# DLRM tower kernel: the first unit's gather indices, and the store-and-reload of the last subtile's Gram pairs

A Trainium2 kernel in raw Bass, reviewed for correctness before it was run.

## The reference

~~~python
import numpy as np
import jax
import jax.numpy as jnp
def _softmax(x, axis=-1):
    return jax.nn.softmax(x, axis=axis)
def _gelu(x):
    return jax.nn.gelu(x, approximate=True)
def _silu(x):
    return jax.nn.silu(x)
def _sigmoid(x):
    return jax.nn.sigmoid(x)
def _layernorm(x, axis=-1, eps=1e-05):
    m = jnp.mean(x, axis=axis, keepdims=True)
    v = jnp.var(x, axis=axis, keepdims=True)
    return (x - m) / jnp.sqrt(v + eps)
def _scatter_add(tgt, idx, src, axis=0):
    return tgt.at[idx].add(src)
def _segment_sum(src, seg, n):
    return jax.ops.segment_sum(src, seg, n)
kernel_name = 'mk_dlrm_tower_d1_rec_r8_f8644c'
def setup_inputs(seed: int=0):
    np.random.seed(seed)
    _w = jnp.asarray
    def _rec_inputs():
        import jax
        import jax.numpy as jnp
        _tk = jax.random.key(seed)
        ids = jnp.stack([jax.random.randint(jax.random.fold_in(_tk, 200 + f), (2048,), 0, v, jnp.int32) for f, v in enumerate([1000, 12500, 12500, 12500, 12500, 1000, 1250, 125000, 1250, 1000, 1000, 1000, 12500, 1000, 1250, 1250, 1250, 1000, 1000, 1000, 12500, 1250, 1000, 12500, 1250, 1000])], axis=1)
        tbl_0 = 0.05 * jax.random.normal(jax.random.fold_in(_tk, 500 + 0), (1000, 128), jnp.float32)
        tbl_1 = 0.05 * jax.random.normal(jax.random.fold_in(_tk, 500 + 1), (12500, 128), jnp.float32)
        tbl_2 = 0.05 * jax.random.normal(jax.random.fold_in(_tk, 500 + 2), (12500, 128), jnp.float32)
        tbl_3 = 0.05 * jax.random.normal(jax.random.fold_in(_tk, 500 + 3), (12500, 128), jnp.float32)
        tbl_4 = 0.05 * jax.random.normal(jax.random.fold_in(_tk, 500 + 4), (12500, 128), jnp.float32)
        tbl_5 = 0.05 * jax.random.normal(jax.random.fold_in(_tk, 500 + 5), (1000, 128), jnp.float32)
        tbl_6 = 0.05 * jax.random.normal(jax.random.fold_in(_tk, 500 + 6), (1250, 128), jnp.float32)
        tbl_7 = 0.05 * jax.random.normal(jax.random.fold_in(_tk, 500 + 7), (125000, 128), jnp.float32)
        tbl_8 = 0.05 * jax.random.normal(jax.random.fold_in(_tk, 500 + 8), (1250, 128), jnp.float32)
        tbl_9 = 0.05 * jax.random.normal(jax.random.fold_in(_tk, 500 + 9), (1000, 128), jnp.float32)
        tbl_10 = 0.05 * jax.random.normal(jax.random.fold_in(_tk, 500 + 10), (1000, 128), jnp.float32)
        tbl_11 = 0.05 * jax.random.normal(jax.random.fold_in(_tk, 500 + 11), (1000, 128), jnp.float32)
        tbl_12 = 0.05 * jax.random.normal(jax.random.fold_in(_tk, 500 + 12), (12500, 128), jnp.float32)
        tbl_13 = 0.05 * jax.random.normal(jax.random.fold_in(_tk, 500 + 13), (1000, 128), jnp.float32)
        tbl_14 = 0.05 * jax.random.normal(jax.random.fold_in(_tk, 500 + 14), (1250, 128), jnp.float32)
        tbl_15 = 0.05 * jax.random.normal(jax.random.fold_in(_tk, 500 + 15), (1250, 128), jnp.float32)
        tbl_16 = 0.05 * jax.random.normal(jax.random.fold_in(_tk, 500 + 16), (1250, 128), jnp.float32)
        tbl_17 = 0.05 * jax.random.normal(jax.random.fold_in(_tk, 500 + 17), (1000, 128), jnp.float32)
        tbl_18 = 0.05 * jax.random.normal(jax.random.fold_in(_tk, 500 + 18), (1000, 128), jnp.float32)
        tbl_19 = 0.05 * jax.random.normal(jax.random.fold_in(_tk, 500 + 19), (1000, 128), jnp.float32)
        tbl_20 = 0.05 * jax.random.normal(jax.random.fold_in(_tk, 500 + 20), (12500, 128), jnp.float32)
        tbl_21 = 0.05 * jax.random.normal(jax.random.fold_in(_tk, 500 + 21), (1250, 128), jnp.float32)
        tbl_22 = 0.05 * jax.random.normal(jax.random.fold_in(_tk, 500 + 22), (1000, 128), jnp.float32)
        tbl_23 = 0.05 * jax.random.normal(jax.random.fold_in(_tk, 500 + 23), (12500, 128), jnp.float32)
        tbl_24 = 0.05 * jax.random.normal(jax.random.fold_in(_tk, 500 + 24), (1250, 128), jnp.float32)
        tbl_25 = 0.05 * jax.random.normal(jax.random.fold_in(_tk, 500 + 25), (1000, 128), jnp.float32)
        _rk = jax.random.fold_in(_tk, 7)
        r_dense_features = -0.000520686 + 1.00062 * jax.random.normal(jax.random.fold_in(_rk, 101), (2048, 128), jnp.float32)
        W_top1 = 0.0405887 * jax.random.normal(jax.random.fold_in(_tk, 801), (607, 512), jnp.float32)
        W_top2 = 0.0441942 * jax.random.normal(jax.random.fold_in(_tk, 802), (512, 256), jnp.float32)
        W_top3 = 0.0625 * jax.random.normal(jax.random.fold_in(_tk, 803), (256, 1), jnp.float32)
        b_top1 = jnp.zeros((512,), jnp.float32)
        b_top2 = jnp.zeros((256,), jnp.float32)
        return (r_dense_features, ids, tbl_0, tbl_1, tbl_2, tbl_3, tbl_4, tbl_5, tbl_6, tbl_7, tbl_8, tbl_9, tbl_10, tbl_11, tbl_12, tbl_13, tbl_14, tbl_15, tbl_16, tbl_17, tbl_18, tbl_19, tbl_20, tbl_21, tbl_22, tbl_23, tbl_24, tbl_25, W_top1, b_top1, W_top2, b_top2, W_top3)
    r_dense_features, ids, tbl_0, tbl_1, tbl_2, tbl_3, tbl_4, tbl_5, tbl_6, tbl_7, tbl_8, tbl_9, tbl_10, tbl_11, tbl_12, tbl_13, tbl_14, tbl_15, tbl_16, tbl_17, tbl_18, tbl_19, tbl_20, tbl_21, tbl_22, tbl_23, tbl_24, tbl_25, W_top1, b_top1, W_top2, b_top2, W_top3 = _rec_inputs()
    def _L0_rec_setup():
        import jax, jax.numpy as jnp
        import numpy as np
        F = 26
        N = F + 1
        _TRIU_I, _TRIU_J = np.triu_indices(N, k=1)
        key = jax.random.key(seed)
        k1, k2 = jax.random.split(key)
        B, D = (2048, 128)
        dense_features = jax.random.normal(k1, (B, D), dtype=jnp.float32)
        sparse_features = jax.random.normal(k2, (B, F, D), dtype=jnp.float32)
        return {'dense_features': dense_features, 'sparse_features': sparse_features}
    _L0_rec_all = _L0_rec_setup()
    _L0_rec_in = {k: v for k, v in _L0_rec_all.items() if k in ()}
    del _L0_rec_all
    return {'r_dense_features': r_dense_features, 'ids': ids, 'tbl_0': tbl_0, 'tbl_1': tbl_1, 'tbl_2': tbl_2, 'tbl_3': tbl_3, 'tbl_4': tbl_4, 'tbl_5': tbl_5, 'tbl_6': tbl_6, 'tbl_7': tbl_7, 'tbl_8': tbl_8, 'tbl_9': tbl_9, 'tbl_10': tbl_10, 'tbl_11': tbl_11, 'tbl_12': tbl_12, 'tbl_13': tbl_13, 'tbl_14': tbl_14, 'tbl_15': tbl_15, 'tbl_16': tbl_16, 'tbl_17': tbl_17, 'tbl_18': tbl_18, 'tbl_19': tbl_19, 'tbl_20': tbl_20, 'tbl_21': tbl_21, 'tbl_22': tbl_22, 'tbl_23': tbl_23, 'tbl_24': tbl_24, 'tbl_25': tbl_25, 'W_top1': W_top1, 'b_top1': b_top1, 'W_top2': W_top2, 'b_top2': b_top2, 'W_top3': W_top3}
def reference(r_dense_features, ids, tbl_0, tbl_1, tbl_2, tbl_3, tbl_4, tbl_5, tbl_6, tbl_7, tbl_8, tbl_9, tbl_10, tbl_11, tbl_12, tbl_13, tbl_14, tbl_15, tbl_16, tbl_17, tbl_18, tbl_19, tbl_20, tbl_21, tbl_22, tbl_23, tbl_24, tbl_25, W_top1, b_top1, W_top2, b_top2, W_top3):
    import jax
    import jax.numpy as jnp
    def _L0_rec_ref(dense_features, sparse_features):
        import jax, jax.numpy as jnp
        import numpy as np
        F = 26
        N = F + 1
        _TRIU_I, _TRIU_J = np.triu_indices(N, k=1)
        combined = jnp.concatenate([dense_features[:, None, :], sparse_features], axis=1)
        interactions = jnp.einsum('bnd,bmd->bnm', combined, combined)
        interactions_flat = interactions[:, _TRIU_I, _TRIU_J]
        return jnp.concatenate([dense_features, interactions_flat], axis=1)
    e = jnp.stack([tbl_0[ids[:, 0]], tbl_1[ids[:, 1]], tbl_2[ids[:, 2]], tbl_3[ids[:, 3]], tbl_4[ids[:, 4]], tbl_5[ids[:, 5]], tbl_6[ids[:, 6]], tbl_7[ids[:, 7]], tbl_8[ids[:, 8]], tbl_9[ids[:, 9]], tbl_10[ids[:, 10]], tbl_11[ids[:, 11]], tbl_12[ids[:, 12]], tbl_13[ids[:, 13]], tbl_14[ids[:, 14]], tbl_15[ids[:, 15]], tbl_16[ids[:, 16]], tbl_17[ids[:, 17]], tbl_18[ids[:, 18]], tbl_19[ids[:, 19]], tbl_20[ids[:, 20]], tbl_21[ids[:, 21]], tbl_22[ids[:, 22]], tbl_23[ids[:, 23]], tbl_24[ids[:, 24]], tbl_25[ids[:, 25]]], axis=1)
    z = _L0_rec_ref(r_dense_features, e)
    z = z.reshape(z.shape[0], -1)
    h = jnp.concatenate([z, r_dense_features], axis=1)
    h = jnp.maximum(h @ W_top1 + b_top1, 0.0)
    h = jnp.maximum(h @ W_top2 + b_top2, 0.0)
    y = h @ W_top3
    return y
_drawn_inputs = setup_inputs
def setup_inputs(seed=0):
    import zlib
    import numpy as np
    out = dict(_drawn_inputs(seed))
    spreads = {'b_top1': (0.0, 0.1), 'b_top2': (0.0, 0.1)}
    factors = {}
    for name, (base, spread) in spreads.items():
        noise = np.random.default_rng([zlib.crc32(name.encode()), seed]).standard_normal(out[name].shape)
        drawn = base * np.exp(spread * noise) if base else spread * noise
        out[name] = jnp.asarray(drawn.astype(out[name].dtype))
    for name, factor in factors.items():
        out[name] = (out[name] * factor).astype(out[name].dtype)
    return out
~~~

## The kernel before

This version passed the check below.

~~~python
from contextlib import ExitStack
import concourse.bass as bass
from concourse import mybir
F32 = mybir.dt.float32
F32R = mybir.dt.float32r
I32 = mybir.dt.int32
U32 = mybir.dt.uint32
ALU = mybir.AluOpType
ACT = mybir.ActivationFunctionType
P = 128
SUB = 128
UNIT = 2 * SUB
HOT = (0, 5, 9, 10, 11, 13, 17)
NTAB = 26
NF = NTAB + 1
COLD = tuple(t for t in range(NTAB) if t not in HOT)
ORDER = tuple(1 + t for t in COLD) + (0,) + tuple(1 + t for t in HOT)
NCOLD, NHOT = len(COLD), len(HOT)
NPAIR = NF * (NF - 1) // 2
ZCH = 3
ZP = NPAIR // ZCH
CIRCLE = (NF - 1) // 2
ZN = NF // ZCH
WIDE = NF + CIRCLE
PB = 4
BATCHES = [list(range(k, min(k + PB, NCOLD))) for k in range(0, NCOLD, PB)]
NB = len(BATCHES)
DENSE = NCOLD
SLOT = 32
MROWS = 3 * SLOT + NF
QUADS = SUB // 4
GQ = 8
GB = QUADS // GQ
AHEAD = 2
STEP = ("G4 G5 G6 T0 G7 L2 T1 L3 L4 T2 L5 L6 T3 H0 H1 D0 T4 I0 H2 H3 T5 "
        "G0 G1 T6 H4 G2 T7 H5 G3 T8 A0 T9 I1 A1 H6").split()
VECTOR_STEP = "L2 G4 G5 L3 G6 G7 L4 L5 L6 A0 G0 A1 G1 G2 W0 G3".split()
FIRST = ("S0 S1 S2 L0 S3 L1 S4 L2 S5 L3 T0 S6 T1 L4 T2 L5 T3 D0 T4 I0 L6 T5 G0 G1 T6 G2 G3 T7 A0 T8 A1 T9 I1").split()
STORES = ((0, CIRCLE + 1, 1, NF, 1),
          (CIRCLE + 1, NF, CIRCLE + 2, NF, CIRCLE + 2),
          (CIRCLE + 1, NF, NF, WIDE, 0))
def pair_rows():
    at, k = {}, P
    for a in range(NF):
        for b in range(a + 1, NF):
            at[a, b] = k
            k += 1
    pairs = [(ORDER[n], ORDER[(n + d) % NF]) for n in range(NF) for d in range(1, CIRCLE + 1)]
    return [at[min(p), max(p)] for p in pairs]
def reached(eng, semaphore, value):
    if not isinstance(value, int) or value > 0:
        eng.wait_ge(semaphore, value)
def items(kinds, step=STEP):
    return [(x[0], int(x[1:])) for x in step if x[0] in kinds]
def sum_items(kinds, step=STEP):
    n, out = 0, []
    for kind, k in items(kinds, step):
        out.append((kind, k, n))
        n += kind in "LHA"
    return out
def settle(eng, passed):
    eng.sem_inc(passed, 1)
def dlrm(nc, dense_by_dim, ids, ids_by_table, tables, W1, b1, W2, b2, W3, out):
    D, B = dense_by_dim.shape
    H1, H2 = W2.shape
    O1, O2 = H1 // P, H2 // P
    NU = B // UNIT
    NSUM = O1 + O2 + 1
    assert O2 == 2 and O1 <= 4
    for kind, start, count in (("T", 0, 2 * NB), ("A", 0, AHEAD), ("L", AHEAD, NHOT - AHEAD), ("H", 0, NSUM)):
        assert items(kind) == [(kind, start + k) for k in range(count)]
    assert STEP.index("A0") > STEP.index(f"H{NSUM - 2}")
    assert items("G") == [("G", (GB + k) % (2 * GB)) for k in range(2 * GB)]
    CH = {t: -(-tables[t].shape[0] // P) for t in HOT}
    assert len(set(CH.values())) == 1
    NCH = CH[HOT[0]]
    TP = tables[HOT[0]].shape[0] // NCH
    assert TP * NCH == tables[HOT[0]].shape[0] and D == P
    HC = NCH // 2
    PIECES = 2 * NHOT
    scratch = nc.dram_tensor("gram_scratch", [2, NF * (WIDE + 1) + 1, SUB], F32, kind="Internal").ap()
    blocks = [scratch[a, 0:NF * WIDE, :].rearrange("(n w) s -> n w s", w=WIDE) for a in range(2)]
    with ExitStack() as ctx:
        def sb(name, shape, dt=F32):
            return ctx.enter_context(nc.sbuf_tensor(name, shape, dt))
        def ps(name, shape, dt=F32):
            return ctx.enter_context(nc.psum_tensor(name, shape, dt))
        def sem(name):
            return ctx.enter_context(nc.semaphore(name))
        ident = sb("ident", [P, P])
        row_number = sb("row_number", [P, NCH])
        w1 = sb("w1", [P, 1 + ZCH, H1])
        w2 = sb("w2", [P, O1, H2])
        w3 = sb("w3", [P, O2])
        ones = sb("ones", [P, 1])
        bias1 = sb("bias1", [P, O1])
        bias2 = sb("bias2", [P, O2])
        hot_hi = sb("hot_hi", [P, NHOT, NCH, D], F32R)
        hot_lo = sb("hot_lo", [P, NHOT, NCH, D], F32R)
        all_ids = sb("all_ids", [P, 2 * NU, NTAB], I32)
        ids_now = sb("ids_now", [P, 2, NTAB], I32)
        rows = sb("rows", [P, 2, NCOLD, D])
        hot_ids = sb("hot_ids", [P, NHOT, UNIT], I32)
        onehot = sb("onehot", [P, 2, 2, HC, UNIT], F32R)
        feats = sb("feats", [P, 4, SUB, SLOT])
        gram = sb("gram", [P, NF, SUB])
        z = sb("z", [P, ZCH, UNIT])
        dense_t = sb("dense_t", [P, 2, UNIT])
        h1 = sb("h1", [P, O1, UNIT])
        h2 = sb("h2", [P, O2, UNIT])
        weighed = sb("weighed", [P, UNIT])
        y = sb("y", [P, 2 * NU])
        w1_tail = h1[:, :, :].rearrange("p c n -> p (c n)")[:, 0:H1]
        turned = ps("turned", [P, 2, PB, P])
        sums = ps("sums", [P, 2, 2 * UNIT])
        quads = ps("quads", [P, 2, GQ, P])
        last_sums = [quads[:, h // 2, h % 2 * GQ // 2, :] for h in range(O1)]
        ident_zero, ident_ready, rownum_ready = sem("ident_zero"), sem("ident_ready"), sem("rownum_ready")
        pad_ready = sem("pad_ready")
        w_loaded = sem("w_loaded")
        w1_merged = sem("w1_merged")
        staged = [sem(f"staged{t}") for t in range(NHOT)]
        hi_ready, hot_ready = sem("hi_ready"), sem("hot_ready")
        sp_passed, pool_passed = sem("sp_passed"), sem("pool_passed")
        ids_loaded, ids_ready = sem("ids_loaded"), sem("ids_ready")
        dense_loaded = sem("dense_loaded")
        rows_loaded = [[sem(f"rows_loaded{a}_{k}") for k in range(NB)] for a in range(2)]
        hot_ids_loaded = sem("hot_ids_loaded")
        turned_ready, turned_taken = sem("turned_ready"), sem("turned_taken")
        onehot_ready, onehot_used = sem("onehot_ready"), sem("onehot_used")
        sum_ready, sum_taken = sem("sum_ready"), sem("sum_taken")
        weighed_part, weighed_ready = sem("weighed_part"), sem("weighed_ready")
        quads_ready, quads_taken_v, quads_taken_s = sem("quads_ready"), sem("quads_taken_v"), sem("quads_taken_s")
        gram_stored = sem("gram_stored")
        z_loaded = [sem("z_loaded0"), sem("z_loaded1")]
        last_z_loaded = [sem(f"last_z_loaded{c}") for c in range(ZCH)]
        out_stored = sem("out_stored")
        def stage(t):
            per_buffer = SUB * SLOT // (NCH * D)
            at = t % per_buffer * NCH * D
            return feats[0:TP, 2 + t // per_buffer, :, :].rearrange("p s f -> p (s f)")[:, at:at + NCH * D]
        def sums_before(u):
            fewer = AHEAD if isinstance(u, int) and u == NU - 1 else 0
            return NHOT + AHEAD + (NHOT + NSUM) * u - fewer
        def sum_done(u, kind, k):
            return sums_before(u) + next(n for a, b, n in sum_items("LHA") if (a, b) == (kind, k)) + 1
        def features(q, first, count):
            return feats[:, q, :, first:first + count].rearrange("p s f -> p f s")
        block = ctx.enter_context(nc.Block())
        @block.sync
        def _(sp):
            def load_hot_ids(u):
                reached(sp, onehot_ready, PIECES * u)
                settle(sp, sp_passed)
                sp.dma_start(hot_ids[0:TP, :, :],
                             ids_by_table[0:NHOT, bass.ds(u * UNIT, UNIT)].unsqueeze(0).to_broadcast([TP, NHOT, UNIT])
                             ).then_inc(hot_ids_loaded, 16)
            def load_dense(u, par):
                sp.dma_start(dense_t[:, par, :], dense_by_dim[:, bass.ds(u * UNIT, UNIT)]).then_inc(dense_loaded, 16)
            def store_and_load(u, a, last=False):
                sp.wait_ge(quads_taken_v, 2 * GB * u + (a + 1) * GB)
                sp.wait_ge(quads_taken_s, 2 * GB * u + (a + 1) * GB)
                settle(sp, sp_passed)
                for n0, n1, w0, w1_, m0 in STORES:
                    sp.dma_start(blocks[a][n0:n1, w0:w1_, :], gram[n0:n1, m0:m0 + w1_ - w0, :]
                                 ).then_inc(gram_stored, 16)
                sp.wait_ge(gram_stored, 16 * len(STORES) * (2 * u + a + 1))
                settle(sp, sp_passed)
                for c in range(ZCH):
                    at = c * ZN * (WIDE + 1) + 1
                    pairs = scratch[a, at:at + ZN * (WIDE + 1), :].rearrange("(n w) s -> n w s", n=ZN)
                    sp.dma_start(z[0:ZP, c, a * SUB:(a + 1) * SUB], pairs[:, 0:CIRCLE, :]
                                 ).then_inc(last_z_loaded[c] if last else z_loaded[a], 16)
            def step(u, par, last=False):
                store_and_load(u, 1)
                load_dense(u + 1, 1 - par)
                if not last:
                    load_hot_ids(u + 2)
                sp.wait_ge(sum_ready, sum_done(u, "H", O1 - 1))
                store_and_load(u + 1, 0)
            sp.dma_start(all_ids[:, :, :], ids.rearrange("(t p) f -> p t f", p=P)).then_inc(ids_loaded, 16)
            load_hot_ids(0)
            load_dense(0, 0)
            for t in range(NHOT):
                sp.dma_start(stage(t), tables[HOT[t]].rearrange("(p c) d -> p (c d)", c=NCH)).then_inc(staged[t], 16)
            sp.dma_start(w1[:, 0, :], W1[0:P, :]).then_inc(w_loaded, 16)
            sp.dma_start(w1_tail[:, :], W1[P + NPAIR:2 * P + NPAIR, :]).then_inc(w_loaded, 16)
            sp.dma_start(w1[0:ZP, 1:1 + ZCH, :], W1[P:P + NPAIR, :].rearrange("(c p) n -> p c n", p=ZP)
                         ).then_inc(w_loaded, 16)
            sp.dma_start(w2[:, :, :], W2.rearrange("(c p) n -> p c n", p=P)).then_inc(w_loaded, 16)
            sp.dma_start(w3[:, :], W3).then_inc(w_loaded, 16)
            sp.dma_start(bias1[:, :], b1).then_inc(w_loaded, 16)
            sp.dma_start(bias2[:, :], b2).then_inc(w_loaded, 16)
            load_hot_ids(1)
            store_and_load(0, 0)
            step(0, 0)
            with sp.Fori(0, NU // 2 - 2) as i:
                step(2 * i + 1, 1)
                step(2 * i + 2, 0)
            step(NU - 3, 1)
            step(NU - 2, 0, last=True)
            store_and_load(NU - 1, 1, last=True)
            sp.wait_ge(sum_taken, sums_before(NU - 1) + 2 * NSUM)
            sp.dma_start(out, y[:, :]).then_inc(out_stored, 16)
            sp.wait_ge(out_stored, 16)
        @block.gpsimd
        def _(pool):
            nc.gpsimd.memset(ident[:, :], 0.0).then_inc(ident_zero, 1)
            pool.wait_ge(ident_zero, 1)
            nc.gpsimd.affine_select(out=ident[:, :], in_=ident[:, :], compare_op=ALU.not_equal, fill=1.0, base=0,
                                    pattern=[[-1, P]], channel_multiplier=1).then_inc(ident_ready, 1)
            nc.gpsimd.iota(row_number[:, :], pattern=[[1, NCH]], base=0, channel_multiplier=NCH,
                           allow_small_or_imprecise_dtypes=True).then_inc(rownum_ready, 1)
            def step(u):
                for a in range(2):
                    pool.wait_ge(ids_ready, 2 * u + a + 1)
                    settle(pool, pool_passed)
                    for k, batch in enumerate(BATCHES):
                        for f in batch:
                            nc.gpsimd.indirect_dma_start(
                                out=rows[:, a, f, :], out_offset=None, in_=tables[COLD[f]],
                                in_offset=bass.IndirectOffsetOnAxis(
                                    ap=ids_now[:, a, COLD[f]:COLD[f] + 1].bitcast(U32), axis=0),
                            ).then_inc(rows_loaded[a][k], 16)
            step(0)
            with pool.Fori(1, NU) as u:
                step(u)
        @block.tensor
        def _(pe):
            def transposes(u, k):
                a, b = k // NB, k % NB
                pe.wait_ge(rows_loaded[a][b], 16 * len(BATCHES[b]) * (u + 1))
                reached(pe, turned_taken, 2 * NB * u + k - 1)
                for n, f in enumerate(BATCHES[b]):
                    last = nc.tensor.transpose(turned[:, k % 2, n, :], rows[:, a, f, :], ident[:, :])
                last.then_inc(turned_ready, 1)
            def lookup(u, par, t, n, bank):
                reached(pe, sum_taken, n - 1)
                for c2 in range(2):
                    pe.wait_ge(onehot_ready, PIECES * u + 2 * t + c2 + 1)
                    for c in range(HC):
                        chunk = c2 * HC + c
                        pick = onehot[0:TP, (NHOT * par + t) % 2, c2, c, :]
                        nc.tensor.matmul(sums[:, bank, 0:UNIT], hot_hi[0:TP, t, chunk, :], pick,
                                         start=(chunk == 0), stop=False)
                        last = nc.tensor.matmul(sums[:, bank, 0:UNIT], hot_lo[0:TP, t, chunk, :], pick,
                                                start=False, stop=(chunk == NCH - 1))
                    last.then_inc(sum_ready if c2 else onehot_used, 1)
            def products(u, par, b):
                q = 2 * par + b // GB
                if b == 0:
                    pe.wait_ge(sum_taken, NHOT if isinstance(u, int) and u == 0 else sum_done(u - 1, "L", NHOT - 1))
                if b % GB == 0:
                    pe.wait_ge(turned_taken, 2 * NB * u + (b // GB + 1) * NB)
                reached(pe, quads_taken_v, 2 * GB * u + b - 1)
                reached(pe, quads_taken_s, 2 * GB * u + b - 1)
                for g in range(GQ):
                    s = 4 * (b % GB * GQ + g)
                    four = feats[:, q, s:s + 4, :]
                    rows_of = four.rearrange("p s f -> p (s f)")[:, 0:MROWS]
                    last = nc.tensor.matmul(quads[0:MROWS, b % 2, g, 0:4 * NF], rows_of,
                                            four[:, :, 0:NF], start=True, stop=True)
                last.then_inc(quads_ready, 1)
            def layer_sum(u, par, h, before, n, bank, subtiles=(0, 1)):
                cols = slice(subtiles[0] * SUB, (subtiles[-1] + 1) * SUB)
                width = len(subtiles) * SUB
                pe.wait_ge(sum_taken, n - 1)
                if h < O1:
                    units = slice(h * P, (h + 1) * P)
                    terms = [(w1[:, 0, units], dense_t[:, par, cols])]
                    terms += [(w1[0:ZP, 1 + c, units], z[0:ZP, c, cols]) for c in range(ZCH)]
                elif h < O1 + O2:
                    terms = [(w2[:, c, (h - O1) * P:(h - O1 + 1) * P], h1[:, c, cols]) for c in range(O1)]
                else:
                    pe.wait_ge(weighed_ready, u + subtiles[0] + 1)
                    for a in subtiles:
                        last = nc.tensor.matmul(sums[:, bank, a:a + 1], weighed[:, a * SUB:(a + 1) * SUB], ones[:, :],
                                                start=True, stop=True)
                    last.then_inc(sum_ready, 1)
                    return
                for k, (lhs, rhs) in enumerate(terms):
                    if h == 0 and k == 1:
                        for a in subtiles:
                            pe.wait_ge(z_loaded[a], 16 * ZCH * (u + 1))
                    if h == O1 and k == O1 - 1:
                        pe.wait_ge(sum_taken, before)
                    last = nc.tensor.matmul(sums[:, bank, 0:width], lhs, rhs,
                                            start=(k == 0), stop=(k == len(terms) - 1))
                last.then_inc(sum_ready, 1)
            def step(u, par, last=False):
                for kind, k, n in sum_items("TLGH" if last else "TLGHA"):
                    bank = (sums_before(par) + n) % 2
                    if kind == "T":
                        transposes(u + 1, k)
                    elif kind == "L":
                        lookup(u + 1, 1 - par, k, sums_before(u) + n, bank)
                    elif kind == "A":
                        lookup(u + 2, par, k, sums_before(u) + n, bank)
                    elif kind == "G":
                        products(u if k >= GB else u + 1, par if k >= GB else 1 - par, k)
                    else:
                        layer_sum(u, par, k, sum_done(u, "H", k - 1) if k else 0, sums_before(u) + n, bank)
            pe.wait_ge(rownum_ready, 1)
            pe.wait_ge(ident_ready, 1)
            for kind, k, n in sum_items("TLGA", FIRST):
                if kind == "T":
                    transposes(0, k)
                elif kind == "L":
                    pe.wait_ge(hot_ready, k + 1)
                    lookup(0, 0, k, n, n % 2)
                elif kind == "A":
                    lookup(1, 1, k, n, n % 2)
                else:
                    if k == 0:
                        pe.wait_ge(pad_ready, 1)
                    products(0, 0, k)
            pe.wait_ge(pad_ready, 2)
            pe.wait_ge(w_loaded, 16 * 7)
            pe.wait_ge(w1_merged, 1)
            step(0, 0)
            with pe.Fori(0, NU // 2 - 2) as i:
                step(2 * i + 1, 1)
                step(2 * i + 2, 0)
            step(NU - 3, 1)
            step(NU - 2, 0, last=True)
            for k in range(GB, 2 * GB):
                products(NU - 1, 1, k)
            for h in range(NSUM):
                n = sums_before(NU - 1) + h
                if h == NSUM - 1:
                    pe.wait_ge(quads_taken_v, 2 * GB * NU)
                    pe.wait_ge(quads_taken_s, 2 * GB * NU)
                    for k in range(O1):
                        nc.tensor.matmul(last_sums[k], w1[:, 0, k * P:(k + 1) * P], dense_t[:, 1, SUB:UNIT],
                                         start=True, stop=False)
                layer_sum(NU - 1, 1, h, n, n, n % 2, (0,))
            for c in range(ZCH):
                pe.wait_ge(last_z_loaded[c], 16)
                for k in range(O1):
                    last = nc.tensor.matmul(last_sums[k], w1[0:ZP, 1 + c, k * P:(k + 1) * P], z[0:ZP, c, SUB:UNIT],
                                            start=False, stop=(c == ZCH - 1))
                    if c == ZCH - 1:
                        last.then_inc(sum_ready, 1)
            for h in range(O1, NSUM - 1):
                n = sums_before(NU - 1) + NSUM + h
                layer_sum(NU - 1, 1, h, n, n, n % 2, (1,))
            n = sums_before(NU - 1) + 2 * NSUM - 1
            for c in range(O2):
                pe.wait_ge(sum_taken, n - 1 + c)
                last = nc.tensor.matmul(sums[:, n % 2, 1:2], h2[:, c, SUB:UNIT], w3[:, c:c + 1],
                                        start=(c == 0), stop=(c == O2 - 1))
            last.then_inc(sum_ready, 1)
        def take_quads(eng, copy, taken, samples, u, b):
            eng.wait_ge(quads_ready, 2 * GB * u + b + 1)
            if b % GB == 0:
                reached(eng, gram_stored, 16 * len(STORES) * (2 * u + b // GB))
            for s in samples:
                block_s = quads[32 * s:32 * s + NF, b % 2, :, s * NF:(s + 1) * NF]
                at = 4 * (b % GB) * GQ + s
                last = copy(gram[0:NF, :, at:at + 4 * GQ - s:4], block_s.rearrange("p g m -> p m g"))
            last.then_inc(taken, 1)
        @block.vector
        def _(dve):
            nc.vector.memset(ones[:, :], 1.0)
            nc.vector.memset(feats[:, 0:2, :, NF:SLOT], 0.0).then_inc(pad_ready, 1)
            def make_onehot(u, par, t):
                if t == 0:
                    dve.wait_ge(hot_ids_loaded, 16 * u + 16)
                for c2 in range(2):
                    if c2 == 0:
                        reached(dve, onehot_used, NHOT * u + t - 1)
                    elif t >= 2:
                        reached(dve, sum_ready, lookup_done(u, t - 2))
                    elif not isinstance(u, int) or u > 0:
                        reached(dve, sum_ready, lookup_done(u - 1, NHOT - 2 + t))
                    for c in range(HC):
                        chunk = c2 * HC + c
                        last = nc.vector.tensor_scalar(onehot[0:TP, (NHOT * par + t) % 2, c2, c, :],
                                                       hot_ids[0:TP, t, :], row_number[0:TP, chunk:chunk + 1], None,
                                                       ALU.is_equal)
                    last.then_inc(onehot_ready, 1)
            def lookup_done(u, t):
                if isinstance(u, int) and u == 0:
                    return t + 1
                if t >= AHEAD:
                    return sum_done(u - 1, "L", t)
                return NHOT + t + 1 if isinstance(u, int) and u == 1 else sum_done(u - 2, "A", t)
            def weigh(weighings, sums_made, subtiles=(0, 1)):
                cols = slice(subtiles[0] * SUB, (subtiles[-1] + 1) * SUB)
                dve.wait_ge(sum_taken, sums_made)
                nc.vector.tensor_scalar(weighed[:, cols], h2[:, 0, cols], w3[:, 0:1], None, ALU.mult
                                        ).then_inc(weighed_part, 1)
                dve.wait_ge(weighed_part, weighings + 1)
                nc.vector.scalar_tensor_tensor(weighed[:, cols], h2[:, 1, cols], w3[:, 1:2], weighed[:, cols],
                                               ALU.mult, ALU.add).then_inc(weighed_ready, 1)
            def take(u, k):
                take_quads(dve, nc.vector.tensor_copy, quads_taken_v, (0, 1), u, k)
            def step(u, par, last=False):
                for kind, k in items("LGW" if last else "LGWA", VECTOR_STEP):
                    if kind == "L":
                        make_onehot(u + 1, 1 - par, k)
                    elif kind == "A":
                        make_onehot(u + 2, par, k)
                    elif kind == "W":
                        weigh(u, sum_done(u, "H", O1 + O2 - 1))
                    else:
                        take(u if k >= GB else u + 1, k)
            dve.wait_ge(rownum_ready, 1)
            for t in range(NHOT):
                dve.wait_ge(hi_ready, t + 1)
                nc.vector.tensor_tensor(hot_lo[0:TP, t, :, :].rearrange("p c d -> p (c d)"), stage(t),
                                        hot_hi[0:TP, t, :, :].rearrange("p c d -> p (c d)").bitcast(F32),
                                        ALU.subtract).then_inc(hot_ready, 1)
                make_onehot(0, 0, t)
            take(0, 0)
            make_onehot(1, 1, 0)
            take(0, 1)
            take(0, 2)
            make_onehot(1, 1, 1)
            take(0, 3)
            dve.wait_ge(w_loaded, 16 * 7)
            nc.vector.tensor_tensor(w1[:, 0, :], w1[:, 0, :], w1_tail, ALU.add).then_inc(w1_merged, 1)
            step(0, 0)
            with dve.Fori(0, NU // 2 - 2) as i:
                step(2 * i + 1, 1)
                step(2 * i + 2, 0)
            step(NU - 3, 1)
            step(NU - 2, 0, last=True)
            for k in range(GB, 2 * GB):
                take(NU - 1, k)
            weigh(NU - 1, sums_before(NU - 1) + O1 + O2, (0,))
        @block.scalar
        def _(act):
            def take_turned(u, par, k):
                a, batch = k // NB, BATCHES[k % NB]
                act.wait_ge(turned_ready, 2 * NB * u + k + 1)
                nc.scalar.activation(features(2 * par + a, batch[0], len(batch)), turned[:, k % 2, 0:len(batch), :],
                                     ACT.Copy).then_inc(turned_taken, 1)
            def place_ids(u, a):
                nc.scalar.activation(ids_now[:, a, :], all_ids[:, bass.ds(2 * u + a, 1), :].squeeze(1), ACT.Copy
                                     ).then_inc(ids_ready, 1)
            def place_dense(u, par):
                act.wait_ge(dense_loaded, 16 * u + 16)
                nc.scalar.activation(feats[:, 2 * par:2 * par + 2, :, DENSE],
                                     dense_t[:, par, :].rearrange("p (a s) -> p a s", a=2), ACT.Copy)
            def take_lookup(par, t, n, bank):
                act.wait_ge(sum_ready, n + 1)
                nc.scalar.activation(feats[:, 2 * par:2 * par + 2, :, 1 + NCOLD + t],
                                     sums[:, bank, 0:UNIT].rearrange("p (a s) -> p a s", a=2), ACT.Copy
                                     ).then_inc(sum_taken, 1)
            def take_layer(u, h, n, bank, subtiles=(0, 1), last=False):
                cols = slice(subtiles[0] * SUB, (subtiles[-1] + 1) * SUB)
                width = len(subtiles) * SUB
                act.wait_ge(sum_ready, n + 1)
                if h < O1:
                    o, bias = h1[:, h, cols], bias1[:, h:h + 1]
                elif h < O1 + O2:
                    o, bias = h2[:, h - O1, cols], bias2[:, h - O1:h - O1 + 1]
                else:
                    nc.scalar.activation(y[:, bass.ds(2 * u + subtiles[0], len(subtiles))],
                                         sums[:, bank, subtiles[0]:subtiles[-1] + 1], ACT.Copy).then_inc(sum_taken, 1)
                    return
                made = last_sums[h] if last and h < O1 else sums[:, bank, 0:width]
                nc.scalar.activation(o, made, ACT.Relu, bias=bias).then_inc(sum_taken, 1)
            def take(u, k):
                take_quads(act, lambda o, i: nc.scalar.activation(o, i, ACT.Copy), quads_taken_s, (2, 3), u, k)
            def step(u, par, last=False):
                for kind, k, n in sum_items("TLGHD" if last else "TLGHDIA"):
                    bank = (sums_before(par) + n) % 2
                    if kind == "T":
                        take_turned(u + 1, 1 - par, k)
                    elif kind == "D":
                        place_dense(u + 1, 1 - par)
                    elif kind == "I":
                        place_ids(u + 2, k)
                    elif kind == "L":
                        take_lookup(1 - par, k, sums_before(u) + n, bank)
                    elif kind == "A":
                        take_lookup(par, k, sums_before(u) + n, bank)
                    elif kind == "G":
                        take(u if k >= GB else u + 1, k)
                    else:
                        take_layer(u, k, sums_before(u) + n, bank)
            act.wait_ge(ids_loaded, 16)
            for a in range(2):
                place_ids(0, a)
            for kind, k, n in sum_items("STLGDAI", FIRST):
                if kind == "S":
                    act.wait_ge(staged[k], 16)
                    nc.scalar.activation(hot_hi[0:TP, k, :, :].rearrange("p c d -> p (c d)"), stage(k), ACT.Copy
                                         ).then_inc(hi_ready, 1)
                elif kind == "T":
                    take_turned(0, 0, k)
                elif kind == "D":
                    place_dense(0, 0)
                elif kind == "I":
                    place_ids(1, k)
                elif kind == "L":
                    take_lookup(0, k, n, n % 2)
                elif kind == "A":
                    act.wait_ge(hot_ready, NHOT)
                    take_lookup(1, k, n, n % 2)
                    if k == 0:
                        act.wait_ge(pad_ready, 1)
                        nc.scalar.activation(feats[:, 2:4, :, NF:SLOT], feats[:, 0:2, :, NF:SLOT], ACT.Copy
                                             ).then_inc(pad_ready, 1)
                else:
                    take(0, k)
            act.wait_ge(w_loaded, 16 * 7)
            act.wait_ge(w1_merged, 1)
            step(0, 0)
            with act.Fori(0, NU // 2 - 2) as i:
                step(2 * i + 1, 1)
                step(2 * i + 2, 0)
            step(NU - 3, 1)
            step(NU - 2, 0, last=True)
            for k in range(GB, 2 * GB):
                take(NU - 1, k)
            for a in range(2):
                for h in range(NSUM):
                    n = sums_before(NU - 1) + a * NSUM + h
                    take_layer(NU - 1, h, n, n % 2, (a,), last=(a == 1))
def kernel(**inputs):
    import numpy as np
    import concourse.bacc as bacc
    from concourse.bass_utils import run_bass_kernel_spmd as run
    nc = bacc.Bacc("TRN2", target_bir_lowering=False, num_devices=1)
    arrays = {}
    def given(name, a):
        a = np.ascontiguousarray(a)
        arrays[name] = a
        return nc.dram_tensor(name, a.shape, mybir.dt.from_np(a.dtype), kind="ExternalInput").ap()
    B = inputs["r_dense_features"].shape[0]
    dense_by_dim = given("dense_by_dim", np.asarray(inputs["r_dense_features"]).T)
    ids = given("ids", inputs["ids"])
    ids_by_table = given("ids_by_table", np.asarray(inputs["ids"]).T[list(HOT)])
    tables = [given(f"table{t}", inputs[f"tbl_{t}"]) for t in range(NTAB)]
    W1 = np.asarray(inputs["W_top1"])
    order = list(range(P)) + pair_rows() + list(range(P + NPAIR, 2 * P + NPAIR))
    W1 = given("W1", W1[order])
    W2 = given("W2", inputs["W_top2"])
    b1, b2, W3 = (given(n, np.asarray(inputs[n]).reshape(-1, P).T) for n in ("b_top1", "b_top2", "W_top3"))
    out = nc.dram_tensor("out", [P, B // P], F32, kind="ExternalOutput").ap()
    dlrm(nc, dense_by_dim, ids, ids_by_table, tables, W1, b1, W2, b2, W3, out)
    return run(nc, [arrays], core_ids=[0]).results[0]["out"].T.reshape(B, 1)
~~~

## The change

The change shortens the two ends of the pipeline. At the start, GpSimd gathers the first unit's cold embedding rows straight from `all_ids`, so it no longer waits for ScalarE to copy those ids into `ids_now`. At the end, the first Gram store of the last subtile gets its own semaphore, so the first third of the pair rows can be reloaded while the other two stores are still in flight. An assert ties that third to the rows the first store covers.

~~~diff
--- before.py
+++ after.py
@@ -66,8 +66,9 @@
     O1, O2 = H1 // P, H2 // P
     NU = B // UNIT
     NSUM = O1 + O2 + 1
     assert O2 == 2 and O1 <= 4
+    assert ZN <= STORES[0][1]
     for kind, start, count in (("T", 0, 2 * NB), ("A", 0, AHEAD), ("L", AHEAD, NHOT - AHEAD), ("H", 0, NSUM)):
         assert items(kind) == [(kind, start + k) for k in range(count)]
     assert STEP.index("A0") > STEP.index(f"H{NSUM - 2}")
     assert items("G") == [("G", (GB + k) % (2 * GB)) for k in range(2 * GB)]
@@ -131,8 +132,9 @@
         sum_ready, sum_taken = sem("sum_ready"), sem("sum_taken")
         weighed_part, weighed_ready = sem("weighed_part"), sem("weighed_ready")
         quads_ready, quads_taken_v, quads_taken_s = sem("quads_ready"), sem("quads_taken_v"), sem("quads_taken_s")
         gram_stored = sem("gram_stored")
+        last_rows_stored = sem("last_rows_stored")
         z_loaded = [sem("z_loaded0"), sem("z_loaded1")]
         last_z_loaded = [sem(f"last_z_loaded{c}") for c in range(ZCH)]
         out_stored = sem("out_stored")
         def stage(t):
@@ -156,22 +158,28 @@
                              ids_by_table[0:NHOT, bass.ds(u * UNIT, UNIT)].unsqueeze(0).to_broadcast([TP, NHOT, UNIT])
                              ).then_inc(hot_ids_loaded, 16)
             def load_dense(u, par):
                 sp.dma_start(dense_t[:, par, :], dense_by_dim[:, bass.ds(u * UNIT, UNIT)]).then_inc(dense_loaded, 16)
+            def load_pairs(a, c, loaded):
+                at = c * ZN * (WIDE + 1) + 1
+                pairs = scratch[a, at:at + ZN * (WIDE + 1), :].rearrange("(n w) s -> n w s", n=ZN)
+                sp.dma_start(z[0:ZP, c, a * SUB:(a + 1) * SUB], pairs[:, 0:CIRCLE, :]).then_inc(loaded, 16)
             def store_and_load(u, a, last=False):
                 sp.wait_ge(quads_taken_v, 2 * GB * u + (a + 1) * GB)
                 sp.wait_ge(quads_taken_s, 2 * GB * u + (a + 1) * GB)
                 settle(sp, sp_passed)
-                for n0, n1, w0, w1_, m0 in STORES:
+                for k, (n0, n1, w0, w1_, m0) in enumerate(STORES):
                     sp.dma_start(blocks[a][n0:n1, w0:w1_, :], gram[n0:n1, m0:m0 + w1_ - w0, :]
-                                 ).then_inc(gram_stored, 16)
-                sp.wait_ge(gram_stored, 16 * len(STORES) * (2 * u + a + 1))
-                settle(sp, sp_passed)
-                for c in range(ZCH):
-                    at = c * ZN * (WIDE + 1) + 1
-                    pairs = scratch[a, at:at + ZN * (WIDE + 1), :].rearrange("(n w) s -> n w s", n=ZN)
-                    sp.dma_start(z[0:ZP, c, a * SUB:(a + 1) * SUB], pairs[:, 0:CIRCLE, :]
-                                 ).then_inc(last_z_loaded[c] if last else z_loaded[a], 16)
+                                 ).then_inc(last_rows_stored if last and k == 0 else gram_stored, 16)
+                if last:
+                    sp.wait_ge(last_rows_stored, 16)
+                    load_pairs(a, 0, last_z_loaded[0])
+                    sp.wait_ge(gram_stored, 16 * (len(STORES) * (2 * u + a + 1) - 1))
+                else:
+                    sp.wait_ge(gram_stored, 16 * len(STORES) * (2 * u + a + 1))
+                    settle(sp, sp_passed)
+                for c in range(1 if last else 0, ZCH):
+                    load_pairs(a, c, last_z_loaded[c] if last else z_loaded[a])
             def step(u, par, last=False):
                 store_and_load(u, 1)
                 load_dense(u + 1, 1 - par)
                 if not last:
@@ -210,22 +218,24 @@
             nc.gpsimd.affine_select(out=ident[:, :], in_=ident[:, :], compare_op=ALU.not_equal, fill=1.0, base=0,
                                     pattern=[[-1, P]], channel_multiplier=1).then_inc(ident_ready, 1)
             nc.gpsimd.iota(row_number[:, :], pattern=[[1, NCH]], base=0, channel_multiplier=NCH,
                            allow_small_or_imprecise_dtypes=True).then_inc(rownum_ready, 1)
-            def step(u):
+            def gather(a, subtile_ids):
+                for k, batch in enumerate(BATCHES):
+                    for f in batch:
+                        t = COLD[f]
+                        nc.gpsimd.indirect_dma_start(
+                            out=rows[:, a, f, :], out_offset=None, in_=tables[t],
+                            in_offset=bass.IndirectOffsetOnAxis(ap=subtile_ids[:, t:t + 1].bitcast(U32), axis=0),
+                        ).then_inc(rows_loaded[a][k], 16)
+            pool.wait_ge(ids_loaded, 16)
+            for a in range(2):
+                gather(a, all_ids[:, a, :])
+            with pool.Fori(1, NU) as u:
                 for a in range(2):
-                    pool.wait_ge(ids_ready, 2 * u + a + 1)
+                    pool.wait_ge(ids_ready, 2 * u + a - 1)
                     settle(pool, pool_passed)
-                    for k, batch in enumerate(BATCHES):
-                        for f in batch:
-                            nc.gpsimd.indirect_dma_start(
-                                out=rows[:, a, f, :], out_offset=None, in_=tables[COLD[f]],
-                                in_offset=bass.IndirectOffsetOnAxis(
-                                    ap=ids_now[:, a, COLD[f]:COLD[f] + 1].bitcast(U32), axis=0),
-                            ).then_inc(rows_loaded[a][k], 16)
-            step(0)
-            with pool.Fori(1, NU) as u:
-                step(u)
+                    gather(a, ids_now[:, a, :])
         @block.tensor
         def _(pe):
             def transposes(u, k):
                 a, b = k // NB, k % NB
@@ -481,10 +491,8 @@
                         take(u if k >= GB else u + 1, k)
                     else:
                         take_layer(u, k, sums_before(u) + n, bank)
             act.wait_ge(ids_loaded, 16)
-            for a in range(2):
-                place_ids(0, a)
             for kind, k, n in sum_items("STLGDAI", FIRST):
                 if kind == "S":
                     act.wait_ge(staged[k], 16)
                     nc.scalar.activation(hot_hi[0:TP, k, :, :].rearrange("p c d -> p (c d)"), stage(k), ACT.Copy
~~~

## The check

The check is the build for the chip, then a run in the instruction-level simulator with its race detector on. The run must end, and the outputs must be finite and agree with the reference within bounds. The ways it can end:

A. it passes
B. a data race: two accesses to the same memory (SBUF, PSUM or DRAM) that nothing orders, a PSUM bank conflict among them
C. a semaphore race: a wait that different increments can meet, or an increment or clear that is not ordered with a wait and can change what the wait sees
D. deadlock or hang: instructions wait on each other for ever, whether the build finds the cycle, the simulator stops, or the run times out
E. NaN or inf turns up in an output or on the way
F. wrong values: finite, but they differ from the reference by more than the check allows
G. a read of memory that was never written or still holds another tile's data, or an access out of bounds
H. the build refuses the kernel: no space, an operand or instruction that the hardware rules do not allow, or a check of the builder such as low-precision accumulation
I. the chip stops the program with an error

## The review, before the run

**Early reload in `store_and_load(..., last=True)`.** This is the riskiest edit, because a DRAM read now overlaps DRAM writes to the same scratch.
- With NF=27, CIRCLE=13, WIDE=40 and ZN=9, `load_pairs(a, 0, ...)` starts at row 1 with pitch 41. It reads block row n, columns n+1 to n+13, for n=0..8.
- That is rows 0..8 and columns 1..21. `STORES[0]` writes rows 0..13 and columns 1..26, so everything read has been written by the store that `last_rows_stored` covers.
- In flat units the read spans 1..341. The other two stores begin at row 14, at 14·40+15=575 or later, so even whole intervals are disjoint.
- Chunks 1 and 2 need all three stores. SP has by then passed both `sp.wait_ge(last_rows_stored, 16)` and the `gram_stored` wait. The assert holds, 9 <= 14.

**`gram_stored` counts.**
- Through (NU-1, 0), with NU=8, there are 45 stores, giving 720. The last `take_quads` on VectorE and ScalarE waits for 48·(2·7+1)=720, so it never needs the diverted increment.
- The final pair of stores brings the total to 47·16=752. SP waits for 16·(3·16-1)=752, the full sum, so partial completions of two DMAs cannot meet it.
- `last_rows_stored` gets one increment of 16 and has one wait.

**Reuse of `z` and scratch.**
- The earlier load writes `z[0:117, 0, 128:256]`. Its last readers are unit NU-2's first-layer matmuls.
- SP passed `sp.wait_ge(sum_ready, sum_done(u, "H", O1 - 1))` in `step(NU - 2, ...)` before this. Those matmuls had also waited for the previous reads of scratch half 1.
- Concurrent unit NU-1 work on subtile 0 reads columns 0..127 only. Nothing rewrites `gram` afterwards.
- PE still waits for each `last_z_loaded[c]`, and its `last_sums` banks are unchanged.

**Direct gather from `all_ids`.**
- The only writer is one SP DMA, and `pool.wait_ge(ids_loaded, 16)` waits for its full count. ScalarE keeps its own `ids_loaded` wait and only reads.
- `all_ids[:, a, :]` is tokens a·128+p, the subtile that `place_ids(0, a)` used to copy. The slice is [128,1] int32 viewed as uint32, the same form as before with a larger partition pitch.

**`ids_ready` recount.**
- The first increments now come from `place_ids(1, 0)` and `place_ids(1, 1)`. Pool waits for 2u+a-1: 1 and 2 at u=1, and 13 and 14 at u=7.
- ScalarE places ids for units 1..7, which gives 14 increments. No other engine waits on it, so there is no shortfall and no early pass.

**`rows` and `ids_now` reuse.**
- `gather(0, ids_now)` at u=1 needs `I0`, which stands after `T4` in `FIRST`. All five transposes of subtile 0 have then read `rows`. `I1` stands after `T9` likewise.
- Rewriting `ids_now` for unit 2 follows the unit 1 transposes, which waited for `rows_loaded`. The gathers have consumed their indices by then.
- `rows_loaded` still gains 16 per gather, and unit 1's gathers cannot start before unit 0's waits have passed.

**Dropped `settle` calls.** This place deserves the least trust: DMAs now follow a wait directly. The waits are constants outside any loop. The unchanged `sp.wait_ge(sum_taken, ...)` followed by `sp.dma_start(out, y[:, :])` already has that form. The Trainium skill's "DMA: Bandwidth & Descriptors" says the issuing sequencer waits before dispatch, so later DMAs on that engine also follow the wait. Every loop path keeps its `settle`.

**Remaining points.** There is one more semaphore, about 50 in all. No buffer grows, no arithmetic changes, and no new read touches unwritten memory. No engine waits on a later step of its own chain.

Chances: A 91%, B 4%, C 1%, D 1%, E 0.5%, F 1%, G 0.5%, H 1%, I 0%.

Forecast: A

## The result

The version passed the check.

## Which parts matter

Each of these was run through the same check:

- the change without its part at lines 164 to 173 (from `for n0, n1, w0, w1_, m0 in STORES:`) of the kernel before: passed the check
- the change without its part at lines 214 to 227 (from `def step(u):`) of the kernel before: deadlocked ("DeadlockException: Deadlock detected! / simulate(): machine quiescent with 44 timeline(s) still parked — deadlock: /   core 0 I-2759: parked on SemWait { wait: SyncWait { sync_type: semaphore, id: 113, ant_name: Some("hi_ready"), wait_mode: sem_ge_imm, wait_value: Some(7), wait_reg: None }, receive_overhead_ns: 7 }")

## Why

The two edits are independent. The first-unit edit drops a copy on ScalarE and changes Pool's waits to match, and must be complete. The last-subtile edit splits one wait in two and must match the layout of the scratch.

**First-unit ids.** Before, ScalarE ran `place_ids(0, a)` and Pool waited for `ids_ready` at `2 * u + a + 1`. Now Pool waits once with `pool.wait_ge(ids_loaded, 16)` and gathers from `all_ids[:, a, :]`, whose only writer is that one DMA. The two first increments of `ids_ready` are gone, so the loop waits for `2 * u + a - 1`.

With NU=8, ScalarE places ids for units 1 to 7, which is 14 increments. Pool waits for 1 and 2 at u=1, and for 13 and 14 at u=7.

`ids_ready` also guards `rows`. In `FIRST`, `I0` stands after `T4`. When the value is 1, ScalarE has taken five turned batches, so PE has finished reading subtile 0 of `rows` and Pool may overwrite it. `I1` stands after `T9` in the same way.

**The run with the Pool part left out shows the coupling.** There Pool still waits for `ids_ready` to reach 1 before its first gather, while ScalarE no longer places unit 0's ids.
- ScalarE's order is S0 S1 S2 L0 S3 L1 S4 L2 S5 L3 T0 S6, with `I0` later, after T4. It stops at T0, waiting for `turned_ready`.
- PE passes L0 to L3 and stops at T0, waiting for `rows_loaded[0][0]`.
- Pool, which would raise that semaphore, waits for `I0`, which ScalarE has yet to reach.

That closes the cycle. The printed waiter, `hi_ready` at 7, fits VectorE at t=6: S0 to S5 precede T0 and give 6, and S6 follows it. VectorE is then held by the cycle and is no part of it. The message names one of 44 parked timelines, so the rest of the chain is read from the code.

Too large an offset in the loop would hang: `2 * u + a + 1` asks for 3 at u=1, and ScalarE raises the third increment after T4 of `step(0)`, which itself needs that gather (not run). One too small would let a gather overwrite `rows`, or use `ids_now`, too early (not run).

**Early reload.** Chunk 0 reads block rows 0 to 8, columns n+1 to n+13, which is flat 1 to 341. `STORES[0]` writes rows 0 to 13, columns 1 to 26. It alone raises `last_rows_stored`, and SP waits for its 16 before `load_pairs(a, 0, last_z_loaded[0])`. The other two stores begin at row 14, flat 575, so the overlap in time touches no common bytes.

Chunk 1 covers rows 9 to 17 and needs all three stores. It comes after the wait for 16·(3·16−1)=752, which is every increment on `gram_stored`. Had the −1 been omitted, SP would wait for 768 and never pass. Had chunk 1 also been released early, its reads of rows 14 to 17 would not be ordered after their stores (neither was run).

The diverted increment starves nobody: the last `take_quads` needs 48·15=720, and the 45 earlier stores supply it.

**What the runs leave open.** The run without lines 164 to 173 passed, so the reload edit is not needed for correctness and the ids edit stands without it. No run weakens a wait in the reload, so its safety rests on the passing run and the arithmetic. No run tests the dropped `settle` calls by themselves, and no timing is shown.

## On a chip

The pass leaves open how the early reload of chunk 0 and the two remaining stores, all in flight on the DMA engines together, behave on silicon. The page "DMA: Bandwidth & Descriptors" in the Trainium skill supports the method: the full completion count of a DMA means its data has landed, and the code waits for exactly that. The same page puts a DMA's semaphore wait on the issuing sequencer before dispatch, which speaks against a need for `settle` before the DMAs that now follow a wait directly; no chip run is shown that tries it.

## The review in hindsight

The forecast was right. Two steps decided it. The first is the `ids_ready` recount, 14 increments against a last wait of 14, together with the observation that `I0` stands after `T4`, so `rows` is free when Pool goes on. The second is the flat-interval comparison, reads in 1 to 341 against stores from 575, with the exact total of 752.

The place it trusted least, the dropped `settle` calls, caused no failure in the check. The run with the Pool part left out shows where the change is brittle: the removal of `place_ids(0, a)` on ScalarE and the new Pool waits are one edit in two places. The review closed this with correct counts, but did not say that either half without the other breaks the count or the order. That is a matter of emphasis. One detail is loose: taken singly, chunk 2 reads rows 18 to 26, which the second and third stores write, so it does not need the first; the wait it gets covers more than it needs, and the conclusion stands.

## What to carry to other kernels

When a change removes a producer's first signals, recount every wait on that semaphore for the first and the last trip, and place the first remaining signal in the producer's own order: here, leaving the consumer unchanged put its first wait behind work that needed the consumer, and the kernel deadlocked. The semaphore printed in a deadlock message may belong to a bystander, so walk each engine to the point where it stops. When a reload is started before all stores are done, compare its address range with the store it waits for and with those still in flight, and wait for the full completion count, as the skill's DMA page requires.
